# A change to a kernel

A Trainium2 kernel in raw Bass. Each change is traced through the code before it is run; then its result is given, and at the end why.

## The inputs

The reference program's inputs, by name, type and shape:

~~~text
x: float32 [16, 56, 128]
ctx_1024: float32 [16, 1500, 128]
mask_BxSxS2_ik1: int32 [16, 56, 1500]
g_xattn: float32 [2]
g_ffn: float32 [2]
L0_xattn_Wq: float32 [128, 128]
L0_xattn_bq: float32 [128]
L0_xattn_Wk: float32 [128, 128]
L0_xattn_bk: float32 [128]
L0_xattn_Wv: float32 [128, 128]
L0_xattn_bv: float32 [128]
L0_xattn_Wo: float32 [128, 128]
L0_xattn_bo: float32 [128]
L0_ffn_gate_w: float32 [128, 8]
L0_ffn_w1: float32 [8, 128, 512]
L0_ffn_b1: float32 [8, 512]
L0_ffn_w2: float32 [8, 512, 128]
L0_ffn_b2: float32 [8, 128]
L1_xattn_wq_kernel: float32 [128, 128]
L1_xattn_wq_bias: float32 [128]
L1_xattn_wk_kernel: float32 [128, 128]
L1_xattn_wk_bias: float32 [128]
L1_xattn_wv_kernel: float32 [128, 128]
L1_xattn_wv_bias: float32 [128]
L1_xattn_wo_kernel: float32 [128, 128]
L1_xattn_wo_bias: float32 [128]
L1_ffn_gate_W: float32 [128, 8]
L1_ffn_W1: float32 [8, 128, 64]
L1_ffn_b1: float32 [8, 64]
L1_ffn_W2: float32 [8, 64, 128]
L1_ffn_b2: float32 [8, 128]
L1_ffn_Ws1: float32 [128, 64]
L1_ffn_bs1: float32 [64]
L1_ffn_Ws2: float32 [64, 128]
L1_ffn_bs2: float32 [128]
L1_ffn_route_scale: float32 []
~~~

## The kernel

This version passes the check below. Parts that the changes do not touch are left out, as marked.

~~~python
from contextlib import ExitStack
import concourse.bass as bass
from concourse import mybir
ALU = mybir.AluOpType
ACT = mybir.ActivationFunctionType
AX = mybir.AxisListType
F32 = mybir.dt.float32
F16 = mybir.dt.float16
I32 = mybir.dt.int32
LAYERS = 2
B, S, D, S2 = 16, 56, 128, 1500
H = 16
HD = D // H
PAIRS = H // 2
PR = 2 * HD
G = B // 2
T = 2 * S
NB = LAYERS * B
KT, KP = 12, 125
CH, CW = 3, 500
KPC = CW // KP
KW = 128
VW = PR + 2
# ... lines 24 to 32 left out
NMAX = CH * PAIRS
MAXES_PER_KT = NMAX // KT
E_LAG = 3
AV_LAG = E_LAG + 2
# ... lines 37 to 41 left out
E1, F1 = 8, 64
NE = 8
# ... lines 44 to 60 left out
def has_a(s):
    return s % 2 == 1 and 3 <= s <= NB + 1
def has_f(s):
    return s % 2 == 0 and 4 <= s <= NB + 2
def has_end(s):
    return s % 2 == 1 and 5 <= s <= NB + 3
def has_mask(s):
    return s == 4 or s % 2 == 0 and B <= s <= NB - 4
def sums_last(s):
    return s == NB + 1
def ends(s):
    return s == NB + 3
def is_batch(n):
    return 0 <= n < NB
# ... lines 75 to 78 left out
def kv_uses(s):
    uses = []
    if has_k(s):
        uses += [(2, "k0", 1), (4, "k1", 1), (6, "k2", 1)]
    if has_v(s):
        first = 7 if has_f(s) else 8
        uses += [(first, "v0", 1), (first + 1, "v1", 1), (10, "v2", 1)]
    return uses
def f_uses(s):
    ct = [(1, "ct", 1)] * has_m(s - 1)
    uses, layer0 = [], layer_of(s - 3) == 0
# ... lines 90 to 112 stand in the diff
    return [(1, u[1]) for u in uses(s - 1) if u[0] == KT - 1 and not is_mid(s - 1, u[1])]
def experts_of(l, i):
    if l == 0:
        return 2 * i, 2 * i + 1
# ... lines 117 to 120 left out
def gelu_parts(s):
    return 0 if not has_f(s) else 4 if layer_of(s - 3) == 0 else 2
def columns_of(e):
    return slice(D * (e % 4), D * (e % 4 + 1))
def before(uses, s, freed=False):
    return sum(u[2] if freed else 1 for t in range(-1, s) for u in uses(t))
def upto(uses, s, name, freed=False):
    n = before(uses, s, freed)
    for u in uses(s):
        n += u[2] if freed else 1
        if u[1] == name:
            return n
    raise KeyError((s, name))
# ... lines 134 to 176 left out
def build(nc, x, ctxT, mask, wpack, bqrow, bcast, wo, bvc, w1_0, w2_0, b2_0, w1_1, w2_1, b2_1, ws2, bs1, out):
    with ExitStack() as ctx:
        def sb(name, shape, dt=F32):
            return ctx.enter_context(nc.sbuf_tensor(name, shape, dt))
        def ps(name, shape):
            return ctx.enter_context(nc.psum_tensor(name, shape, F32))
        def sem(name):
            return ctx.enter_context(nc.semaphore(name))
# ... lines 185 to 190 left out
        gains = sb("gains", [128, 4])
        tbo = sb("tbo", [T, LAYERS, D])
# ... lines 193 to 199 left out
        ws2b = sb("ws2b", [F1, D])
        bs1b = sb("bs1b", [F1, 1])
        b2x = sb("b2x", [NE + 1, LAYERS, D])
# ... lines 203 to 232 left out
        stf, mvf = sb("stf", [T, 6]), sb("mvf", [T, 2])
        veq, rsq, rkq = sb("veq", [T, 1]), sb("rsq", [T, 1]), sb("rkq", [T, 1])
        vef, rsf = sb("vef", [T, 1]), sb("rsf", [T, 1])
# ... lines 236 to 241 left out
        mx = sb("mx", [T, 2, CH, PAIRS])
        m8 = sb("m8", [T, PAIRS])
        cc = sb("cc", [T, 2, 2, HP], F16)
        ct = sb("ct", [2 * PAIRS, T], F16)
# ... lines 246 to 252 stand in the diff
        lg = sb("lg", [T, NE])
        lmax, lneg = sb("lmax", [T, 1]), sb("lneg", [T, 1])
        ge = sb("ge", [T, NE])
        g1, g2 = sb("g1", [T, NE]), sb("g2", [T, NE])
        gp = sb("gp", [T, NE])
        top, rest = sb("top", [T, 8]), sb("rest", [T, NE])
        gsp = sb("gsp", [T, NE])
        gden, grd = sb("gden", [T, 1]), sb("grd", [T, 1])
        gate = sb("gate", [T, NE + 1])
        gateT = sb("gateT", [NE + 1, T])
        HR = sb("HR", [128, E0 * F0C, T])
        w1raw = HR[:, :, :].rearrange("p c t -> p (c t)")
        ysc = sb("ysc", [T, 2, 4, D])
        acc = sb("acc", [T, 2, D])
        pMX = ps("pMX", [128, 3, 512])
# ... lines 268 to 270 left out
        pF = ps("pF", [128, 512])
        wk_in, bias_in, bc_in = sem("wk_in"), sem("bias_in"), sem("bc_in")
        x0_in, c0_in = sem("x0_in"), [sem(f"c0_in{c}") for c in range(CH)]
        w_in, x_in, f_in, f2_in, wo_in = sem("w_in"), sem("x_in"), sem("f_in"), sem("f2_in"), sem("wo_in")
# ... lines 275 to 286 left out
        init_w = sem("init_w")
# ... lines 288 to 296 left out
        kv_ready, kv_free = sem("kv_ready"), sem("kv_free")
        mx_ready, max_done = sem("mx_ready"), sem("max_done")
        cc_ready = sem("cc_ready")
# ... lines 300 to 305 stand in the diff
        logit_done, gexp_done, gate_done = sem("logit_done"), sem("gexp_done"), sem("gate_done")
        ysum_done = sem("ysum_done")
        gelu_done = sem("gelu_done")
# ... lines 309 to 316 left out
        def groups(f):
            return lambda s: sum(f(t) for t in range(-1, s))
        q_count, a_count, f_count, end_count = groups(has_q), groups(has_a), groups(has_f), groups(has_end)
        gelu_count = groups(gelu_parts)
# ... lines 321 to 337 left out
        def _(sp):
# ... lines 339 to 341 left out
                sp.dma_start(C[:, c * CW:(c + 1) * CW], ctxT[0, :, c * CW:(c + 1) * CW]).then_inc(c0_in[c], 16)
            sp.dma_start(W[:, 2 * D:], wpack[:, 2 * D:]).then_inc(w_in, 16)
            sp.dma_start(X[:, D:].rearrange("t (g d) -> t g d", g=G - 1),
                         x[T:, :].rearrange("(g t) d -> t g d", g=G - 1)).then_inc(x_in, 16)
            sp.dma_start(bc[:, :], bcast.partition_broadcast(128)).then_inc(bc_in, 16)
            def late_loads(s):
                if s == 1:
                    sp.wait_ge(init_w, 4)
                    sp.dma_start(b2x[0:NE, 0, :], b2_0).then_inc(f_in, 16)
                    sp.dma_start(b2x[:, 1, :], b2_1).then_inc(f_in, 16)
                    sp.dma_start(ws2b[:, :], ws2).then_inc(f_in, 16)
                    sp.dma_start(bs1b[:, :], bs1).then_inc(f_in, 16)
                    sp.dma_start(maskin[:, :], mask[0]).then_inc(mask_in, 16)
            def expert_weights(s):
                if s in (1, 2, 3):
                    for e in range(4 * (s - 1), min(4 * s, E0 - 1)) if s < 3 else (E0 - 1,):
                        if e == E0 - 1:
                            sp.wait_ge(w1_split, 1)
# ... lines 360 to 368 left out
            def key_chunk(st, ahead, c):
                n, cols = st.s + ahead, slice(c * CW, (c + 1) * CW)
                dst = n % 2
                sp.wait_ge(klo_done, st.at(lambda s: CH * (s + ahead) + c + 1))
                apart(sp)
                if n >= 2:
                    sp.wait_ge(st_ready, st.at(lambda s: 2 * (KT * (s + ahead - 2) + KPC * (c + 1))))
                    apart(sp)
                if n >= B and n % 2 == 0:
                    sp.wait_ge(maskop_done, st.at(lambda s: CH * ((s + ahead - B) // 2) + c + 1))
                    apart(sp)
                for row, part in ((0, khi), (PR, klo), (2 * PR, khi)):
                    if n < B:
                        for h in range(2):
                            at = HALF * h + row
                            sp.dma_start(kop[at:at + PR, dst, 0:HP, cols], part[HALF * h:HALF * (h + 1), cols]
                                         ).then_inc(kop_in[c], 16)
                    else:
                        sp.dma_start(kop[row:row + PR, dst, :, cols], part[:, cols]).then_inc(kop_in[c], 16)
                if n >= B:
                    half = S * (n % 2)
                    sp.dma_start(kop[MASK0:SHIFT0, dst, :, cols],
                                 maskop[half:half + S, cols].unsqueeze(1).broadcast_to([S, PAIRS, CW])
                                 ).then_inc(kop_in[c], 16)
                if opens_layer(n) and c == CH - 1:
                    sp.dma_start(kop[SHIFT0:ROWS, dst, :, :].rearrange("r p (i n) -> r (p i) n", n=SHW),
                                 shift_rows[:, :].unsqueeze(1).broadcast_to([2, PAIRS * S2 // SHW, SHW])
                                 ).then_inc(kop_in[c], 16)
            def step(st):
                s = st.s
                if has_m(s - 1):
                    sp.wait_ge(f_free, st.at(lambda s: upto(f_uses, s, "ct", True)))
                    apart(sp)
                    for h in range(2):
# ... lines 403 to 407 left out
                        sp.dma_start(to.rearrange("r p j q -> r (p j q)"), ct[PAIRS * h:PAIRS * (h + 1), :]
                                     ).then_inc(shift_in, 16)
                if has_k(s - 1):
                    key_chunk(st, 0, 2)
                if has_m(s):
# ... lines 413 to 420 left out
                            sp.dma_start(qexp[rows, s % 2, 0:HP, :, :], qmax[rows, s % 2, 0:HP, :, :]
                                         ).then_inc(qexp_in[s % 2], 16)
                    else:
                        sp.dma_start(qexp[0:SHIFT0, s % 2, :, :, :], qmax[0:SHIFT0, s % 2, :, :, :]
                                     ).then_inc(qexp_in[s % 2], 16)
                expert_weights(s)
                if s == -1:
                    key_chunk(st, 1, 0)
                if s <= NB - 3:
                    if s == -1:
                        sp.wait_ge(init_clo, CH)
                    else:
                        sp.wait_ge(ctx_split, st.at(lambda s: CH * (s + 1)))
                    apart(sp)
                    sp.dma_start(C[:, :], ctxT[(s + 2) % B]).then_inc(c_in, 16)
                if has_k(s):
                    if s >= 0:
                        key_chunk(st, 1, 0)
                    if has_q(s) and s >= 0:
                        sp.wait_ge(f_free, st.at(lambda s: upto(f_uses, s, "q", True)))
                        apart(sp)
                    if s >= 1:
                        sp.wait_ge(mx_ready, st.at(lambda s: NMAX * s))
                        apart(sp)
# ... lines 445 to 452 left out
                if has_k(s):
                    key_chunk(st, 1, 1)
# ... lines 455 to 463 left out
        def _(pool):
# ... lines 465 to 486 left out
            def low_part(st, c):
# ... lines 488 to 490 left out
                pool.wait_ge(kv_free, st.at(lambda s: upto(kv_uses, s, f"k{c}", True)))
# ... lines 492 to 511 left out
            def step(st):
                s = st.s
                linked = [0]
                def link(ins):
                    linked[0] += 1
                    ins.then_inc(pool_link, 1)
                    pool.wait_ge(pool_link, links_before(s) + linked[0])
                if has_q(s):
# ... lines 520 to 527 left out
                    if s >= 1:
                        pool.wait_ge(f_ready, upto(f_uses, s - 2, "qT"))
                        apart(pool)
                    nc.gpsimd.tensor_scalar(xnq[:, :], xg((s + 1) // 2), mvq[:, 0:1], rkq[:, :],
                                            ALU.subtract, ALU.mult).then_inc(xnq_done, 1)
# ... lines 533 to 538 left out
                if is_batch(s - 2):
                    l = layer_of(s - 2)
                    pool.wait_ge(f_free, upto(f_uses, s, "sum", True))
                    apart(pool)
                    if s >= 4:
                        pool.wait_ge(f_ready, upto(f_uses, s - 2 + (s + 1) % 2, "y"))
                        apart(pool)
                    link(nc.gpsimd.tensor_tensor(OM[:, s % 2, :], OM[:, s % 2, :], rden[:, :], ALU.mult))
                    nc.gpsimd.tensor_tensor(ON[:, :, s % 2, :], OM[:, s % 2, :].rearrange("p (r q) -> p r q", r=2),
                                            bvE[:, l, :].unsqueeze(2).broadcast_to([128, 2, S]),
                                            ALU.add).then_inc(on_done, 1)
# ... lines 550 to 553 left out
                if has_a(s):
                    pool.wait_ge(statf_done, a_count(s) + 1)
                    apart(pool)
                    link(nc.gpsimd.tensor_scalar(vef[:, :], mvf[:, 1:2], EPS, None, ALU.add))
                    link(nc.gpsimd.tensor_tensor(rsf[:, :], vef[:, :], mhalf[:, :], ALU.pow))
# ... lines 559 to 572 stand in the diff
                    nc.gpsimd.tensor_tensor(acc[:, 1, :], ysc[:, 0, 0, :], ysc[:, 0, 1, :], ALU.add).then_inc(ysum_done, 1)
                    pool.wait_ge(ysum_done, end_count(s) + 1)
# ... lines 575 to 581 stand in the diff
                    pool.wait_ge(mask_in, 16 * (maskraw_count(s) + 1))
                    apart(pool)
                    nc.gpsimd.tensor_scalar(maskraw[:, :], maskin[:, :], 0, -BIG, ALU.is_equal, ALU.mult
                                            ).then_inc(mask_done, 1)
                assert linked[0] == pool_links(s), (s, linked[0], pool_links(s))
                if s <= NB - 3:
                    for c in range(CH):
# ... lines 589 to 592 left out
                        if s >= 0:
                            pool.wait_ge(kv_ready, st.at(lambda s: upto(kv_uses, s, f"v{c}")))
# ... lines 595 to 601 left out
        def _(act):
# ... lines 603 to 618 left out
            def early_loads(s, kt):
                if s == -1 and kt == 5:
                    act.wait_ge(f_free, upto(f_uses, s, "q", True))
# ... lines 622 to 630 left out
                if s == -1 and kt == 8:
                    act.wait_ge(init_w, 4)
                    for g in range(4):
                        rows = slice(32 * g, 32 * g + PR)
                        act.dma_start(woE[rows, :, :, :], wo.rearrange("l (r g i) n -> g i l r n", r=2, g=4)[g]
                                      ).then_inc(wo_in, 16)
                        act.dma_start(bvE[rows, :, :], bvc.rearrange("l g i r -> g i l r")[g]).then_inc(wo_in, 16)
                if s == 0 and kt == 11:
                    act.wait_ge(bc_in, 16)
                    nc.scalar.activation(gains[:, :], bc[:, GX:GX + 4], ACT.Tanh).then_inc(init_a, 1)
            def exps(st, kt, h):
                back, tile = tile_at(kt, E_LAG)
                if not is_batch(st.s - back):
                    return
                slot = tile % RING
                act.wait_ge(st_ready, st.at(lambda s: 2 * (KT * (s - back) + tile) + h + 1))
                if h == 0 and (st.s > back or tile >= RING):
                    act.wait_ge(av_done, st.at(lambda s: KT * (s - back) + tile - RING + 1))
                nc.scalar.activation(P[0:KP, slot, h * 4 * T:(h + 1) * 4 * T], pST[0:KP, h, 0:4 * T], ACT.Exp,
                                     scale=EXP_SCALE).then_inc(exp_done, 1)
            def gelus(s):
                act.wait_ge(f_free, upto(f_uses, s, "h7", True) if layer_of(s - 3) == 0 else upto(f_uses, s - 1, "h1", True))
                if layer_of(s - 3) == 0:
                    for part in range(4):
                        two = HR[:, 2 * F0C * part:2 * F0C * (part + 1), :]
                        nc.scalar.activation(two, two, ACT.Gelu).then_inc(gelu_done, 1)
                else:
                    nc.scalar.activation(HR[:, 0:4, :], HR[:, 0:4, :], ACT.Gelu).then_inc(gelu_done, 1)
                    nc.scalar.activation(HR[0:F1, 4, :], HR[0:F1, 4, :], ACT.Gelu).then_inc(gelu_done, 1)
            def step(st):
                s = st.s
                def evacuate(kt):
                    for use in [u[1] for u in kv_uses(s) if u[0] == kt]:
                        c = int(use[1])
                        act.wait_ge(kv_ready, st.at(lambda s: upto(kv_uses, s, use)))
# ... lines 666 to 678 left out
                for kt in range(KT):
# ... lines 680 to 697 left out
                    if kt == 11 and has_a(s):
# ... lines 699 to 702 left out
                        else:
                            nc.scalar.activation(ge[:, :], lg[:, :], ACT.Exp, scale=-1.0).then_inc(gexp_done, 1)
# ... lines 705 to 710 left out
        def _(dve):
            Vf = V[:, :, :, :, :].rearrange("k b t p i -> k (b t p) i")
            nc.vector.memset(Vf[:, :, PR:VW], 1.0).then_inc(init_v, 1)
            nc.vector.memset(pO[:, :], 0.0).then_inc(init_w, 1)
            nc.vector.memset(woE[:, :, :, :], 0.0).then_inc(init_w, 1)
            nc.vector.memset(bvE[:, :, :], 0.0).then_inc(init_w, 1)
            nc.vector.memset(b2x[:, 0, :], 0.0).then_inc(init_w, 1)
# ... lines 718 to 744 left out
            def key_bias():
                dve.wait_ge(bias_in, 16 * 5)
                nc.vector.tensor_scalar(bkp[:, :], bkp[:, :], QK_SCALE, None, ALU.mult).then_inc(init_b, 1)
# ... lines 748 to 755 left out
            def masks():
                dve.wait_ge(init_p, 13)
                nc.vector.memset(gate[:, NE:NE + 1], 1.0).then_inc(init_l, 1)
                ig = ident[:, :].rearrange("p (g i) -> p g i", g=4)
                for k, (a, b) in enumerate(((0, HD), (HD, PR), (PR, PR + 1), (PR + 1, VW))):
                    nc.vector.tensor_reduce(rowmask[:, k:k + 1], ig[:, :, a:b], AX.XY, ALU.add).then_inc(init_l, 1)
                dve.wait_ge(init_l, 5)
                nc.vector.tensor_tensor(headmask[:, :], rowmask[:, 0:2], rowmask[:, 2:4], ALU.add).then_inc(init_l, 1)
            def output_biases():
# ... lines 765 to 767 left out
                for l in range(LAYERS):
                    nc.vector.tensor_scalar(tbo[:, l, :], bc[0:T, BO + l * D:BO + (l + 1) * D], gains[0:T, l:l + 1], None,
                                            ALU.mult).then_inc(init_l, 1)
# ... lines 771 to 773 left out
            def step(st):
                s = st.s
                linked = [0]
                def link(ins, alone=False):
                    linked[0] += 1
                    k = linked[0]
                    ins.then_inc(dve_link, 1)
                    dve.wait_ge(dve_link, st.at(lambda s: links_before(s) + k))
                    if alone:
                        apart(dve)
                def ready(sem_, uses, back, name):
                    dve.wait_ge(sem_, st.at(lambda s: upto(uses, s - back, name)))
                def freed(sem_, uses, back, name):
                    dve.wait_ge(sem_, st.at(lambda s: upto(uses, s - back, name, True)))
                def hidden(back, use):
                    e, t = int(use[1]), s - back
                    ready(f_ready, f_uses, back, use)
                    if layer_of(t - 2 if has_a(t) else t - 3) == 0:
                        nc.vector.tensor_tensor(
                            HR[:, F0C * e:F0C * (e + 1), :], pF[:, 0:F0C * T].rearrange("p (c t) -> p c t", c=F0C),
                            w("b1_0")[:, F0C * e:F0C * (e + 1)].unsqueeze(2).broadcast_to([128, F0C, T]),
                            ALU.add).then_inc(f_free, 1)
                    elif e == 0:
                        nc.vector.tensor_tensor(
                            HR[:, 0:4, :], pF[:, 0:4 * T].rearrange("p (c t) -> p c t", c=4),
                            w("b1_1").unsqueeze(2).broadcast_to([128, 4, T]), ALU.add).then_inc(f_free, 1)
                    else:
                        nc.vector.tensor_scalar(HR[0:F1, 4, :], pF[0:F1, 0:T], bs1b[:, 0:1], None, ALU.add
                                                ).then_inc(f_free, 1)
                def from_fh(back, use):
                    if use == "qT":
                        ready(f_ready, f_uses, back, use)
                        nc.vector.tensor_copy(xnqT[:, :], pF[:, 0:T]).then_inc(f_free, 1)
                        nc.vector.tensor_copy(keepT[:, :], pF[0:1, 128:128 + T]).then_inc(f_free, 1)
                    elif use == "q":
                        ready(f_ready, f_uses, back, use)
# ... lines 810 to 813 left out
                        q = pF[:, 0:T].rearrange("p (b q) -> p b q", b=2)
                        own = head_of[:, layer_of(s + 1), :]
                        for j in range(2):
                            link(nc.vector.tensor_scalar(qhi[:, :, j, :], q, own[:, j:j + 1], None, ALU.mult))
                        for j in range(2):
                            nc.vector.scalar_tensor_tensor(out=qlo[:, :, j, :], in0=q, scalar=own[:, j:j + 1],
                                                           in1=qhi[:, :, j, :], op0=ALU.mult, op1=ALU.subtract
                                                           ).then_inc(f_free, 1)
# ... lines 822 to 828 stand in the diff
                            dve.wait_ge(shift_in, 32 * (s - 1))
                        nc.vector.tensor_copy(ct[:, :], pF[0:2 * PAIRS, 0:T // 2].bitcast(F16)).then_inc(f_free, 1)
                    elif use == "sum":
                        if s > 2:
                            dve.wait_ge(on_done, st.at(lambda s: s - 2))
                        nc.vector.reciprocal(rden[:, :], pF[:, 0:T]).then_inc(f_free, 1)
                    elif use == "y":
                        if s >= 5:
                            dve.wait_ge(xnf_done, a_count(s))
                            dve.wait_ge(f_ready, upto(f_uses, s - 2, "xT"))
                        nc.vector.scalar_tensor_tensor(out=xnf[:, :], in0=pF[0:T, 0:D], scalar=gains[0:T, l:l + 1],
# ... lines 840 to 847 stand in the diff
                            link(nc.vector.tensor_copy(xnfT[:, :], pF[:, 0:T]))
                            link(nc.vector.tensor_copy(xfhi[:, :], pF[:, 0:T]))
                            nc.vector.tensor_tensor(xflo[:, :], pF[:, 0:T], xfhi[:, :], ALU.subtract).then_inc(f_free, 1)
                        else:
                            nc.vector.tensor_copy(xnfT[:, :], pF[:, 0:T]).then_inc(f_free, 1)
                    elif use == "lg":
                        nc.vector.tensor_copy(lg[:, :], pF[0:T, 0:NE]).then_inc(f_free, 1)
                        freed(f_free, f_uses, back, use)
                        if l == 0:
                            link(nc.vector.tensor_reduce(lmax[:, :], lg[:, :], AX.X, ALU.max))
                        nc.vector.tensor_scalar(lneg[:, :], lmax[:, :] if l == 0 else lg[:, 0:1], -1.0, None,
                                                ALU.mult).then_inc(logit_done, 1)
                    elif use == "gT":
                        nc.vector.tensor_copy(gateT[:, :], pF[0:NE + 1, 0:T]).then_inc(f_free, 1)
                    elif use == "yb":
# ... lines 863 to 877 stand in the diff
                    else:
                        from_fy(back, use)
                def shares(kt):
                    p = ge if layer_of(s - 3) == 0 else gp
                    if kt == 1:
                        dve.wait_ge(gexp_done, a_count(s))
                        if layer_of(s - 3) == 1:
                            link(nc.vector.tensor_scalar(g1[:, :], ge[:, :], 1.0, None, ALU.add))
                            link(nc.vector.reciprocal(g2[:, :], g1[:, :]))
                            link(nc.vector.tensor_scalar(gp[:, :], g2[:, :], bc[0:T, RS:RS + 1], None, ALU.mult))
                    if kt == 2:
                        link(nc.vector.max(out=top[:, :], in_=p[:, :]))
                    if kt == 3:
                        link(nc.vector.memset(top[:, 2:8], -1.0e30))
                        link(nc.vector.match_replace(out=rest[:, :], in_to_replace=top[:, :], in_values=p[:, :], imm_value=0.0))
                    if kt == 4:
                        link(nc.vector.tensor_tensor(gden[:, :], top[:, 0:1], top[:, 1:2], ALU.add))
                        link(nc.vector.tensor_tensor(gsp[:, :], p[:, :], rest[:, :], ALU.subtract))
                    if kt == 5:
                        link(nc.vector.reciprocal(grd[:, :], gden[:, :]))
                        nc.vector.tensor_scalar(gate[:, 0:NE], gsp[:, :], grd[:, :], None, ALU.mult).then_inc(gate_done, 1)
                def largest(m):
                    c, i = divmod(m, PAIRS)
                    p = HP * (1 - m % 2) + i // 2 if layer_of(s) == 0 else i
                    nc.vector.tensor_reduce(mx[:, s % 2, c, p:p + 1], pMX[0:T, m % 3, 0:CW], AX.X, ALU.max
                                            ).then_inc(max_done, 1)
                if s == 3:
                    dve.wait_ge(f_in, 16 * 4)
                for kt in range(KT):
# ... lines 907 to 910 left out
                    if kt == 0 and has_m(s - 1):
                        dve.wait_ge(max_done, st.at(lambda s: NMAX * s))
                        link(nc.vector.tensor_reduce(m8[:, :], mx[:, (s - 1) % 2, :, :].rearrange("t c p -> t p c"), AX.X, ALU.max))
                        if s > 1:
                            dve.wait_ge(f_ready, st.at(lambda s: upto(f_uses, s - 1, "ct")))
                        mh = m8[:, :].rearrange("t (h p) -> t h p", h=2)
                        link(nc.vector.tensor_scalar(cc[:, :, 0, :], mh, 1.0 / BIG, None, ALU.mult))
                        nc.vector.scalar_tensor_tensor(out=cc[:, :, 1, :], in0=cc[:, :, 0, :], scalar=-BIG, in1=mh,
                                                       op0=ALU.mult, op1=ALU.add).then_inc(cc_ready, 1)
                    if kt == AV_LAG and is_batch(s - 2):
# ... lines 921 to 924 left out
                        om = OM[:, s % 2, :].rearrange("p (r q) -> p r q", r=2)
                        link(nc.vector.tensor_scalar(om, of[:, 0], headmask[:, 0:1], None, ALU.mult))
                        nc.vector.scalar_tensor_tensor(out=om, in0=of[:, 1], scalar=headmask[:, 1:2], in1=om,
# ... lines 928 to 933 stand in the diff
                        largest(m)
                    for use in [u[1] for u in f_uses(s) if u[0] == kt and is_mid(s, u[1])]:
                        from_f(0, use)
                    if has_m(s):
                        m = MAXES_PER_KT * kt + 1
                        dve.wait_ge(mx_ready, st.at(lambda s: NMAX * s + m + 1))
                        largest(m)
                    if has_f(s):
                        shares(kt)
                    if ends(s) and kt == 3:
                        dve.wait_ge(x_done, end_count(s))
                        y0, y1 = ysc[:, 0, 0:2, :], ysc[:, 1, 0:2, :]
                        link(nc.vector.tensor_tensor(y0, y0, ysc[:, 0, 2:4, :], ALU.add))
                        link(nc.vector.tensor_tensor(y1, y1, ysc[:, 1, 2:4, :], ALU.add))
# ... lines 948 to 954 stand in the diff
                                                       op0=ALU.mult, op1=ALU.add).then_inc(x_done, 1)
                    if has_q(s) and kt == 1:
                        if s + 1 >= B:
# ... lines 958 to 964 left out
                        link(nc.vector.bn_stats(stq[:, :], xg((s + 1) // 2)), alone=True)
# ... lines 966 to 982 left out
        def _(pe):
# ... lines 984 to 992 left out
            def score_half(st, kt, h):
                back, tile = tile_at(kt, E_LAG)
# ... lines 995 to 1002 left out
                for i in range(HP):
# ... lines 1004 to 1007 left out
                    mm = nc.tensor.matmul(pST[0:keys.stop - keys.start, h, i * T:(i + 1) * T],
# ... lines 1009 to 1011 left out
                mm.then_inc(st_ready, 1)
            def weigh(st, kt):
                back, last = tile_at(kt, AV_LAG)
# ... lines 1015 to 1017 left out
                if last == 1:
                    pe.wait_ge(kv_free, st.at(lambda s: upto(kv_uses, s - back, "v2", True)))
                    if st.s > back:
                        pe.wait_ge(o_free, st.at(lambda s: s - back))
                for tile in (last - 1, last):
                    for r in range(2):
                        pe.wait_ge(exp_done, 2 * (KT * (st.s - back) + tile) + r + 1)
                        for g in range(4):
                            p = 4 * r + g
                            mm = nc.tensor.matmul(pO[32 * g:32 * g + VW, r * T:(r + 1) * T],
# ... lines 1028 to 1030 left out
                    mm.then_inc(av_done, 1)
            def max_scores(st, m):
# ... lines 1033 to 1038 left out
                if n > 0 or m > 2:
                    pe.wait_ge(max_done, NMAX * n + m - 2)
# ... lines 1041 to 1047 left out
            def step(st):
# ... lines 1049 to 1052 left out
                if s == 3:
                    pe.wait_ge(init_l, 8)
                    pe.wait_ge(f_in, 16 * 4)
                if s == 8:
                    pe.wait_ge(f2_in, 16 * 2)
                def free(sem_, uses, name):
                    first = before(uses, s) == 0 and uses(s)[0][1] == name
                    if not first:
                        def n(s):
                            u = [x for x in uses(s) if x[1] == name][0]
                            return upto(uses, s, name, True) - u[2]
                        pe.wait_ge(sem_, st.at(n))
                def project(kt):
                    for use in [u[1] for u in kv_uses(s) if u[0] == kt]:
                        c = int(use[1])
                        free(kv_free, kv_uses, use)
                        if use[0] == "k":
# ... lines 1070 to 1075 left out
                            for i, (m, x_) in enumerate(((Whi, Chi), (Whi, Clo), (Wlo, Chi))):
                                mm = nc.tensor.matmul(pKV[:, 0:CW], m[:, l, 0, :], x_[:, b, cols],
                                                      start=(i == 0), stop=(i == 2))
                        else:
                            l = layer_of(s)
                            for i in range(KPC):
# ... lines 1082 to 1084 left out
                                for k, (x_, m) in enumerate(((Chi, Whi), (Chi, Wlo), (Clo, Whi))):
                                    mm = nc.tensor.matmul(pKV[0:rows, i * D:(i + 1) * D], x_[:, s % 2, cols], m[:, l, 1, :],
                                                          start=(k == 0), stop=(k == 2))
                        mm.then_inc(kv_ready, 1)
# ... lines 1089 to 1095 stand in the diff
                    elif use == "y":
                        pe.wait_ge(on_done, st.at(lambda s: s - 1))
                        l = layer_of(s - 2)
                        for r in range(2):
                            mm = nc.tensor.matmul(pF[0:T, 0:D], ON[:, r, :, :].rearrange("p b q -> p (b q)"), woE[:, l, r, :],
                                                  start=(r == 0), stop=(r == 1))
                    elif use == "xT":
                        pe.wait_ge(xnf_done, st.at(lambda s: a_count(s) + 1))
                        mm = nc.tensor.transpose(pF[:, 0:T], xnf[:, :], ident[0:T, 0:T])
                    elif use == "lg":
                        mm = nc.tensor.matmul(pF[0:T, 0:NE], xnfT[:, :], w(f"gate{layer_of(s - 2)}"),
                                              start=True, stop=True)
                    elif use == "gT":
                        pe.wait_ge(gate_done, st.at(lambda s: f_count(s) + 1))
                        mm = nc.tensor.transpose(pF[0:NE + 1, 0:T], gate[:, :], ident[0:T, 0:T])
                    elif use == "ct":
                        pe.wait_ge(cc_ready, st.at(lambda s: s))
                        mm = nc.tensor.transpose(pF[0:2 * PAIRS, 0:T // 2].bitcast(F16),
                                                 cc[:, :, :, :].rearrange("t h i p -> t (h i p)"), ident16[0:T, 0:T])
# ... lines 1115 to 1122 stand in the diff
                        if use == "y0" or use == "y1" and layer_of(s - 3) == 0:
                            pe.wait_ge(gelu_done, gelu_count(s) + (0 if sums_last(s) else 1 + int(use[1])))
                        if use == "y2":
                            pe.wait_ge(gelu_done, gelu_count(s))
# ... lines 1127 to 1135 stand in the diff
                                                          start=(c == 0), stop=(c == F0C - 1))
                            else:
# ... lines 1138 to 1144 stand in the diff
                        pe.wait_ge(xnq_done, st.at(lambda s: q_count(s) + 1))
                        nc.tensor.transpose(pF[:, 0:T], xnq[:, :], ident[0:T, 0:T])
                        nc.tensor.transpose(pF[0:1, 128:128 + T], keep[:, :], ident[0:T, 0:T]).then_inc(f_ready, 1)
                    elif use == "q":
# ... lines 1149 to 1155 left out
                        nc.tensor.matmul(pF[:, 0:T], wq, xnqT[:, :], start=True, stop=False)
                        nc.tensor.matmul(pF[:, 0:T], bq, keepT[:, :],
                                         start=False, stop=True).then_inc(f_ready, 1)
                    else:
# ... lines 1160 to 1163 left out
                        if l == 0:
                            for c in range(F0C):
                                for i, (w1, x_) in enumerate(((w1hi, xfhi), (w1hi, xflo), (w1lo, xfhi))):
                                    mm = nc.tensor.matmul(pF[:, c * T:(c + 1) * T], w1[:, e, c * 128:(c + 1) * 128],
                                                          x_[:, :], start=(i == 0), stop=(i == 2))
                        elif e == 0:
                            for c in range(4):
                                mm = nc.tensor.matmul(
                                    pF[:, c * T:(c + 1) * T],
                                    w1b[:, 2 * c:2 * c + 2, :].rearrange("d e f -> d (e f)"),
                                    xnfT[:, :], start=True, stop=True)
                        else:
                            mm = nc.tensor.matmul(pF[0:F1, 0:T], w("ws1"), xnfT[:, :], start=True, stop=True)
                        mm.then_inc(f_ready, 1)
                def issue(use):
                    if use in ("qT", "q") or use[0] == "h":
                        product(use)
                    else:
                        small(use)
# ... lines 1183 to 1185 left out
                for kt in range(KT):
# ... lines 1187 to 1191 left out
                    if experts:
# ... lines 1193 to 1198 left out
                        small("y0")
                        small("y1")
# ... lines 1201 to 1210 left out
                    else:
# ... lines 1212 to 1216 left out
                            max_scores(st, m0)
                        mids(kt)
                        project(kt)
                        if apart_:
# ... lines 1221 to 1226 stand in the diff
    import numpy as np
    import concourse.bacc as bacc
    from concourse.bass_utils import run_bass_kernel_spmd
    def arr(name):
# ... lines 1231 to 1243 left out
    arrays = {
# ... lines 1245 to 1253 left out
        "w1_0": arr("L0_ffn_w1"), "w2_0": arr("L0_ffn_w2"), "b2_0": arr("L0_ffn_b2"),
# ... lines 1255 to 1268 left out
~~~

## The check

Each version is built for the chip and then run in the instruction-level simulator with its race detector on. The run must end, and the outputs must be finite and agree with the reference within bounds. A version can fail by a data race, a semaphore race, a deadlock, NaN or inf, wrong values, a read of memory that it has not written, or a refusal by the build. The simulator fills memory that was never written with NaN and refuses most reads of bytes that still belong to an earlier tile. The race detector takes semaphore waits and drains, with what follows from them, as order. Queue order serves between TensorE's matmuls and transposes, except in the row-tile case below; on another engine it does not order a compute instruction's write after an earlier compute instruction's read, whatever the distance. It also counts as data races, when nothing orders them, two engines on one PSUM bank and 32-partition quadrant, reads included; two matmuls from different row tiles of one tiling mode into one bank and quadrant; and two Pool instructions in which different Q7 cores both read or both write the same 16 partitions, the cores being counted from each operand's start partition. A wait on an engine's compute instruction covers its earlier compute instructions. Most reads of SBUF or PSUM bytes last written under another tensor's name are refused, padding included.

## Change 1, to the kernel above

~~~diff
--- before.py
+++ after.py
@@ -90,23 +90,32 @@
     if has_q(s):
         uses += [(2, "qT", 2), (3, "q", 2)] if s < 0 else [(4, "qT", 2), (6, "q", 2)]
     if has_end(s) and not sums_last(s):
-        uses += [(1, "y2", 0), (2, "y3", 1), (3, "yb", 1)]
+        uses += [(1, "y2", 0), (2, "y3", 1), (3, "yb", 1)] * (not ends(s))
     if is_batch(s - 2):
         uses.append((6 - s % 2, "sum", 1))
-    if sums_last(s):
-        uses += [(5, "y0", 0), (5, "y1", 1), (6, "yb", 1)]
     if has_a(s):
-        uses += [(7, "y", 1)] + [(7, "y2", 0), (7, "y3", 1)] * sums_last(s)
-        uses += [(9, "xT", 1), (10, "h0", 1), (10, "lg", 1), (11, "h1", 1)]
+        uses += [(6 if sums_last(s) else 7, "y", 1), (9, "xT", 1)]
+        uses += [(10, "lg", 1), (10, "h0", 1)] if sums_last(s) else [(10, "h0", 1), (10, "lg", 1)]
+        uses += [(11, "h1", 1)]
     if has_f(s):
         if layer0:
             uses += [(k, f"h{e}", 1) for e, k in zip(range(2, 8), (0, 1, 2, 3, 7, 8))]
         uses.append((6, "gT", 1))
-    if has_f(s) and not sums_last(s + 1):
+    if has_f(s) and s < NB:
         uses += [(10, "y0", 0), (10, "y1", 1)]
     return sorted(ct + uses, key=lambda u: u[0])
+def last_uses(s):
+    if sums_last(s):
+        return [(5, "y0", 0), (5, "y1", 1), (7, "y2", 0), (7, "y3", 1), (7, "yb", 1)]
+    if s == NB + 2:
+        return [(10, "y0", 0), (10, "y1", 1)]
+    if ends(s):
+        return [(1, "yb", 1), (2, "y2", 0), (2, "y3", 1)]
+    return []
+def is_last(s, use):
+    return use in ("y0", "y1", "y2", "y3", "yb") and s > NB
 def is_mid(s, use):
-    return use in ("ct", "h0") or use == "sum" and s % 2 == 0
+    return use == "ct" or use == "h0" and not sums_last(s) or use == "sum" and s % 2 == 0
 def issued_before(uses, s, kt):
     if kt > 0:
         return [(0, u[1]) for u in uses(s) if u[0] == kt - 1 and not is_mid(s, u[1])]
@@ -246,7 +255,7 @@
         OM = sb("OM", [128, 2, T])
         rden = sb("rden", [128, T])
         ON = sb("ON", [128, 2, 2, S])
-        XF = sb("XF", [T, D])
+        XF = sb("XF", [T, 2, D])
         xnf = sb("xnf", [T, D])
         xnfT = sb("xnfT", [128, T])
         xfhi, xflo = sb("xfhi", [128, T], F16), sb("xflo", [128, T], F16)
@@ -300,6 +309,7 @@
         st_ready, exp_done = sem("st_ready"), sem("exp_done")
         av_done, o_free = sem("av_done"), sem("o_free")
         f_ready, f_free = sem("f_ready"), sem("f_free")
+        last_ready, last_free = sem("last_ready"), sem("last_free")
         statq_done, xnq_done = sem("statq_done"), sem("xnq_done")
         statf_done, xnf_done = sem("statf_done"), sem("xnf_done")
         on_done = sem("on_done")
@@ -559,14 +569,20 @@
                     if s >= 5:
                         pool.wait_ge(f_ready, upto(f_uses, s - 2, "xT"))
                         apart(pool)
-                    nc.gpsimd.tensor_scalar(xnf[:, :], XF[:, :], mvf[:, 0:1], rsf[:, :],
+                    nc.gpsimd.tensor_scalar(xnf[:, :], XF[:, s // 2 % 2, :], mvf[:, 0:1], rsf[:, :],
                                             ALU.subtract, ALU.mult).then_inc(xnf_done, 1)
                 if has_end(s) and not ends(s):
-                    pool.wait_ge(f_free, upto(f_uses, s if sums_last(s) else s - 1, "y1", True))
+                    if sums_last(s):
+                        pool.wait_ge(last_free, upto(last_uses, s, "y1", True))
+                    else:
+                        pool.wait_ge(f_free, upto(f_uses, s - 1, "y1", True))
                     apart(pool)
                     y0, y1 = ysc[:, 0, 0:2, :], ysc[:, 1, 0:2, :]
                     link(nc.gpsimd.tensor_tensor(y0, y0, ysc[:, 0, 2:4, :], ALU.add))
-                    pool.wait_ge(f_free, upto(f_uses, s, "y3", True))
+                    if sums_last(s):
+                        pool.wait_ge(last_free, upto(last_uses, s, "y3", True))
+                    else:
+                        pool.wait_ge(f_free, upto(f_uses, s, "y3", True))
                     apart(pool)
                     link(nc.gpsimd.tensor_tensor(y1, y1, ysc[:, 1, 2:4, :], ALU.add))
                     link(nc.gpsimd.tensor_tensor(y0, y0, y1, ALU.add))
@@ -575,7 +591,10 @@
                     apart(pool)
                     g = 2 + layer_of(s - 4)
                     link(nc.gpsimd.tensor_scalar(acc[:, 1, :], acc[:, 1, :], gains[0:T, g:g + 1], None, ALU.mult))
-                    pool.wait_ge(f_free, upto(f_uses, s, "yb", True))
+                    if sums_last(s):
+                        pool.wait_ge(last_free, upto(last_uses, s, "yb", True))
+                    else:
+                        pool.wait_ge(f_free, upto(f_uses, s, "yb", True))
                     apart(pool)
                     nc.gpsimd.tensor_tensor(xg((s - 5) // 2), acc[:, 1, :], acc[:, 0, :], ALU.add).then_inc(x_done, 1)
                 if has_mask(s):
@@ -822,7 +841,12 @@
                     else:
                         hidden(back, use)
                 def from_fy(back, use):
-                    ready(f_ready, f_uses, back, use)
+                    src, freeing = pF, f_free
+                    if is_last(s - back, use):
+                        ready(last_ready, last_uses, back, use)
+                        src, freeing = pMX[:, 2 if use == "yb" else int(use[1]) // 2, :], last_free
+                    else:
+                        ready(f_ready, f_uses, back, use)
                     l = layer_of(s - back - 2)
                     if use == "ct":
                         if s > 1:
@@ -840,8 +864,9 @@
                                                        in1=xg((s - back - 3) // 2), op0=ALU.mult, op1=ALU.add
                                                        ).then_inc(f_free, 1)
                         freed(f_free, f_uses, back, use)
-                        link(nc.vector.tensor_tensor(XF[:, :], xnf[:, :], tbo[:, l, :], ALU.add))
-                        link(nc.vector.bn_stats(stf[:, :], XF[:, :]), alone=True)
+                        xf = XF[:, (s - back) // 2 % 2, :]
+                        link(nc.vector.tensor_tensor(xf, xnf[:, :], tbo[:, l, :], ALU.add))
+                        link(nc.vector.bn_stats(stf[:, :], xf), alone=True)
                         nc.vector.bn_aggr(mvf[:, :], stf[:, :]).then_inc(statf_done, 1)
                     elif use == "xT":
                         if l == 0:
@@ -863,15 +888,15 @@
                         l = layer_of(s - 4)
                         if s >= 7:
                             dve.wait_ge(x_done, end_count(s))
-                        nc.vector.scalar_tensor_tensor(out=acc[:, 0, :], in0=pF[0:T, 0:D], scalar=gains[0:T, 2 + l:3 + l],
-                                                       in1=XF[:, :], op0=ALU.mult, op1=ALU.add).then_inc(f_free, 1)
+                        nc.vector.scalar_tensor_tensor(out=acc[:, 0, :], in0=src[0:T, 0:D], scalar=gains[0:T, 2 + l:3 + l],
+                                                       in1=XF[:, (s - back - 2) // 2 % 2, :], op0=ALU.mult, op1=ALU.add).then_inc(freeing, 1)
                     elif use in ("y1", "y3"):
                         k = int(use[1]) // 2
                         if k == 0 and end_count(s - back):
                             dve.wait_ge(ysum_done, end_count(s - back))
-                        nc.vector.tensor_tensor(ysc[:, k, :, :], pF[0:T, 0:4 * D].rearrange("t (e d) -> t e d", e=4),
+                        nc.vector.tensor_tensor(ysc[:, k, :, :], src[0:T, 0:4 * D].rearrange("t (e d) -> t e d", e=4),
                                                 gate[:, 4 * k:4 * k + 4].unsqueeze(2).broadcast_to([T, 4, D]),
-                                                ALU.mult).then_inc(f_free, 1)
+                                                ALU.mult).then_inc(freeing, 1)
                 def from_f(back, use):
                     if use in ("qT", "q") or use[0] == "h":
                         from_fh(back, use)
@@ -928,6 +953,8 @@
                                                        op0=ALU.mult, op1=ALU.add).then_inc(o_free, 1)
                     for back, use in issued_before(f_uses, s, kt):
                         from_f(back, use)
+                    for back, use in issued_before(last_uses, s, kt):
+                        from_f(back, use)
                     if has_m(s):
                         m = MAXES_PER_KT * kt
                         dve.wait_ge(mx_ready, st.at(lambda s: NMAX * s + m + 1))
@@ -948,7 +975,7 @@
                         link(nc.vector.tensor_tensor(y0, y0, y1, ALU.add))
                         link(nc.vector.tensor_tensor(acc[:, 1, :], ysc[:, 0, 0, :], ysc[:, 0, 1, :], ALU.add))
                     if ends(s) and kt == 11:
-                        dve.wait_ge(f_free, upto(f_uses, s, "yb", True))
+                        dve.wait_ge(last_free, upto(last_uses, s, "yb", True))
                         g = 2 + layer_of(s - 4)
                         nc.vector.scalar_tensor_tensor(out=xg((s - 5) // 2), in0=acc[:, 1, :],
                                                        scalar=gains[0:T, g:g + 1], in1=acc[:, 0, :],
@@ -1089,7 +1116,15 @@
                 def early(use):
                     return use in ("y0", "y1") and not sums_last(s)
                 def small(use):
-                    free(f_free, f_uses, use)
+                    into, signal = pF, f_ready
+                    if is_last(s, use):
+                        into, signal = pMX[:, 2 if use == "yb" else int(use[1]) // 2, :], last_ready
+                        if sums_last(s) and use == "y0":
+                            pe.wait_ge(max_done, NMAX * NB)
+                        if s == NB + 2 and use == "y0":
+                            pe.wait_ge(last_free, before(last_uses, s, True))
+                    else:
+                        free(f_free, f_uses, use)
                     if use == "sum":
                         pe.wait_ge(o_free, st.at(lambda s: s - 1))
                         mm = nc.tensor.matmul(pF[:, 0:T], sel[:, :], OM[:, s % 2, :], start=True, stop=True)
@@ -1115,8 +1150,8 @@
                     elif use == "yb":
                         l = layer_of(s - 4)
                         if l == 1:
-                            nc.tensor.matmul(pF[0:T, 0:D], HR[0:F1, 4, :], ws2b[:, :], start=True, stop=False)
-                        mm = nc.tensor.matmul(pF[0:T, 0:D], gateT[:, :], b2x[:, l, :], start=(l == 0), stop=True)
+                            nc.tensor.matmul(into[0:T, 0:D], HR[0:F1, 4, :], ws2b[:, :], start=True, stop=False)
+                        mm = nc.tensor.matmul(into[0:T, 0:D], gateT[:, :], b2x[:, l, :], start=(l == 0), stop=True)
                     else:
                         if s == 4 or s == 5:
                             pe.wait_ge(w2_in[int(use[1])], 32)
@@ -1127,9 +1162,9 @@
                         l = layer_of(s - 4 if s % 2 else s - 3)
                         i = int(use[1])
                         if l == 1 and i % 2:
-                            pe.wait_ge(f_ready, upto(f_uses, s, f"y{i - 1}"))
+                            pe.wait_ge(signal, upto(last_uses if is_last(s, use) else f_uses, s, f"y{i - 1}"))
                         for e in experts_of(l, i):
-                            o = pF[0:T, columns_of(e)]
+                            o = into[0:T, columns_of(e)]
                             if l == 0:
                                 for c in range(F0C):
                                     mm = nc.tensor.matmul(o, HR[:, F0C * e + c, :], w2a[:, e, c, :],
@@ -1138,7 +1173,7 @@
                                 half = slice(F1 * (e % 2), F1 * (e % 2 + 1))
                                 mm = nc.tensor.matmul(o, HR[half, e // 2, :], w2b[half, e // 2, :],
                                                       start=True, stop=True)
-                    mm.then_inc(f_ready, 1)
+                    mm.then_inc(signal, 1)
                 def product(use):
                     free(f_free, f_uses, use)
                     if use == "qT":
@@ -1221,6 +1256,8 @@
                             max_scores(st, m0 + 1)
                         score_half(st, kt, 1)
                     for use in [u[1] for u in f_uses(s) if u[0] == kt and not is_mid(s, u[1]) and not early(u[1])]:
+                        issue(use)
+                    for use in [u[1] for u in last_uses(s) if u[0] == kt]:
                         issue(use)
             run_steps(step)
 def kernel(**inputs):
~~~

### Trace

1. Diff inventory.
- `f_uses`: the y/yb entries for s > NB leave it, and at s=33 `y` moves to kt 6 and `lg` goes before `h0`.
- `last_uses` and `is_last` are new; `is_mid` no longer holds for `h0` at s=33.
- `XF` becomes `[T, 2, D]`, 512 bytes more per partition.
- Semaphores `last_ready` and `last_free` are added.
- Pool: `xnf` reads `XF[:, s // 2 % 2, :]`, and the s=33 waits use `last_free`.
- DVE: `from_fy` picks `src` and `freeing`, `XF` is indexed, a loop over `last_uses` is added, and the kt 11 wait moves to `last_free`.
- PE: `small` picks `into` and `signal`, with waits only for `y0`, and a `last_uses` issue loop is added.

2. Values. NB = 32. At s=33, `has_a`, `has_end` and `sums_last` hold. At s=34, `has_f` holds. At s=35, `ends` holds.
- `last_ready` counts: s=33 gives y0=1, y1=2, y2=3, y3=4, yb=5. s=34 gives y0=6, y1=7. s=35 gives yb=8, y2=9, y3=10.
- `last_free` counts: s=33 gives y1=1, y3=2, yb=3. s=34 gives y1=4. s=35 gives yb=5, y3=6.
- `f_uses(34)` keeps only `gT` at kt 6. `f_uses(35)` is empty.

3. Do the new banks collide with the max scores? `y0` at s=33 waits `max_done` at `NMAX * NB` = 24*32 = 768, which is every DVE reduction out of pMX. Queue order puts the remaining s=33 uses behind that wait. pMX is free.

4. Is each bank free on reuse? At s=34, `y0` waits `before(last_uses, s, True)` = 3, so all s=33 readers of banks 0, 1 and 2 are done. At s=35, `yb` uses bank 2 and y2/y3 use bank 1, both released by that same value. Bank 0 is not written at s=35. Odd-numbered layer-1 uses wait on `signal` for the preceding even use, 3, 6 or 9, which separates the two row halves within a bank. This closes.

5. Does XF keep the right group? `y` at s=31 writes slot 31//2%2 = 1, and `yb` at s=33 reads (33-2)//2%2 = 1. `y` at s=33 writes slot 0, and `yb` at s=35 reads 33//2%2 = 0. Pool at s=33 reads 33//2%2 = 0. For DVE work one step back, `(s - back)` is used. The slots agree.

6. s=33, reordered `h0`. PE at kt 10 issues `lg`, then `h0`, whose `free` needs lg's release. DVE at kt 11 releases lg, then takes h0. PE's `h1` at kt 11 waits for h0's release. No cycle appears. The HR overwrite by DVE's h0 follows `f_ready` of the PE h0, which lies behind the y2, y3 and yb matmuls of kt 7, and a wait covers the engine's earlier instructions. Ordered.

7. s=33, sources of yb. HR is covered by y0's wait on `gelu_count(33)`, all gelus through s=32. gateT was written at s=32 by the `gT` copy. PE `sum` at s=33 kt 5 runs `free(f_free, ...)`, which includes that release, before yb at kt 7. Both operands are ordered.

8. s=34. ACT runs two gelus in layer 1: first `HR[:, 0:4, :]`, then `HR[0:F1, 4, :]`, one `gelu_done` each. PE y0 waits `gelu_count(s) + ... 1 + int(use[1])` = gelu_count(34)+1, the first only. y1 in layer 1 takes no gelu wait, since the condition is `use == "y1" and layer_of(s - 3) == 0`. It waits only `last_ready` 6, PE's own signal.

9. s=35. The list is now yb at kt 1, then y2 and y3 at kt 2. The old order was y2 (1), y3 (2), yb (3), so y2's `pe.wait_ge(gelu_done, gelu_count(s))` preceded yb. Now yb comes first. Its path in `small`: `is_last` is true, so `free` is skipped. Neither inner wait applies, because both need `y0`. The `yb` branch goes straight to `nc.tensor.matmul(into[0:T, 0:D], HR[0:F1, 4, :], ws2b[:, :], ...)`. Does anything order this read after the second gelu? From step 8, PE has only seen gelu_count(34)+1. The second ACT instruction rewrites `HR[0:F1, 4, :]` in place and increments to +2, a value first awaited by y2, after yb. On printed lines the read and the write are unordered.

10. The second yb operand, gateT. At s=34 DVE runs `nc.vector.tensor_copy(gateT[:, :], pF[0:NE + 1, 0:T]).then_inc(f_free, 1)` at kt 7. Formerly y0 of s=34 went through `free(f_free, ...)` and so covered that increment. Now y0 waits `last_free` ≥ 3, reached by DVE's s=33 yb at kt 8, before the gateT copy. The awaited gelu itself follows ACT's wait on `upto(f_uses, s - 1, "h1", True)`, also before gT. No later PE wait on `f_free` is printed, as nothing in `f_uses` follows gT. So `gateT[:, :]` at s=35 is also read with no order after its DVE write.

11. Could another PE wait close these? At s=35 there are no scores, weighing or projections for a real batch. The step prologue (lines 1049 to 1052) and lines 1183 to 1185 and 1187 to 1191 are left out. They also hold the definition of `experts`, on which single issue of y0/y1 at s=34 depends. They are not guessed at.

12. Remaining consumers. Pool at s=33 waits `last_free` 1, 2 and 3, which match the DVE release order. DVE at s=35 takes yb at kt 2 and y3 at kt 3, before the kt 3 sums. The kt 11 line waits `last_free` 5. No starvation is found.

13. Weighing. The counts and banks agree, so no deadlock is expected. The two missing orders concern the final yb: ACT's second gelu against PE's read of `HR[0:F1, 4, :]`, and DVE's gateT copy against PE's read. The engines run independently, and neither wait is transitive through what PE has observed. In time the values are probably ready, but the race detector asks for order. The forecast is a data race at s=35, kt 1.

Verdict before the run: it fails with a data race (chance of passing: 10 in 100).

### Result

The version failed with a data race.

~~~text
RaceCondition: Single-core race (core 0)
READ(HR) without proper synchronization with prior op WRITE(HR) which is Activation instruction #1068, but this READ is only synchronized with Activation instructions through #1067.
Prior Instruction I-6504 : ACT Activation out=[dt.float32@HR_set+448:[[3584, 64], [1, 112]]] in=[dt.float32@HR_set+448:[[3584, 64], [1, 112]], 0, 1, 0] func=ActivationFunctionType.Gelu  update:S[gelu_done]++1
Current Instruction I-22962 :  PE Matmult out=[dt.float32@pMX_set+1024:[[1536, 112], [1, 128]]] in=[dt.float32@ws2b_set:[[128, 64], [1, 128]], dt.float32@HR_set+448:[[3584, 64], [1, 112]]] start_tensor_calc=True stop_tensor_calc=False tile_size=(64, 128) tile_position=(0, 0) 
~~~

## Trying a fix

Step 9 found it: the READ is `yb` at s=35, #1068 is the second layer-1 Gelu, on `HR[0:F1, 4, :]`, and #1067 is the first, awaited by `y0`. The repair must also order the `gateT` copy of step 10.

~~~diff
--- before.py
+++ after.py
@@ -1124,4 +1124,7 @@
                         if s == NB + 2 and use == "y0":
                             pe.wait_ge(last_free, before(last_uses, s, True))
+                        if ends(s) and use == "yb":
+                            pe.wait_ge(gelu_done, gelu_count(s))
+                            pe.wait_ge(last_free, before(last_uses, s, True))
                     else:
                         free(f_free, f_uses, use)
~~~

`gelu_count(35)` includes both Gelus of s=34. `last_free` at 4 is DVE's `y1` of s=34, queued after the `gateT` copy, so it covers both. Through `last_ready`, DVE's s=35 sum of `ysc[:, 0]` is then also ordered after that `y1`, an order once carried by `f_free`. Neither producer waits on s=35, so no cycle arises. What remains is the left-out `experts` code and the kt 11 wait at 5, with `y3` making 6 earlier. Chance of passing: 85 in 100.

The patched version passed the check.

The passing run shows that the two waits before `yb` at s=35 together satisfy the check; the patched version was not run on a chip. The patch cures the fault. The `last_free` wait was never run alone, so the `gateT` and `ysc` orders it adds are reasoned, not proven. It also orders `yb` after DVE's `y1` evacuation at kt 11 of s=34, which `yb` itself does not need. In its place, a wait on `gT`'s release before `yb`, with a DVE `last_free` wait before the sums, should leave that order out.

## Why change 1 failed

In the kernel before the change, `y2` was issued ahead of `yb`. Its `pe.wait_ge(gelu_done, gelu_count(s))` protected the later read of `HR`, and its `free` on `f_free` protected `gateT`.

The Trainium skill's architecture page gives the rule: engines run independently and synchronize only through semaphores, and unsynced access is a real hazard. A chip could therefore read HR before the gelu lands (not run).

The trace in hindsight. The trace's forecast was right, and step 9 decided it.

Step 4 is false in "3, 6 or 9": `y1` at s=33 is also layer 1 and waits `last_ready` 1, so the values are 1, 3, 6 and 9.

Step 10's `gateT` fault is likely real; in the patched version `yb` waits `last_free` 4, which follows the copy.

Step 12 missed a likely third gap, which the two missing orders of step 13 also leave out. DVE writes `ysc[:, 0]` at s=34 kt 11 and reads it at s=35 kt 3, and no printed wait of the failing version covers that write. Formerly `y2`'s `free` carried it; the patched version carries it through the same `last_free` wait and then `last_ready`.

Step 11 left `experts` open. The patch does not touch it, and the patched version passed.

To carry over. When uses are reordered or moved to a new semaphore, list for each one every operand's last writer, the last readers and writer of what it overwrites, and the waits that earlier uses or the old `free` supplied, same-engine accesses included. Then check that each of these orders is still carried.
